# Gated cross-attention kernel, second attention layer: pad and constant set-up on the Pool engine, RMS-norm statistics, square-sum scratch, and a transpose wait

A Trainium2 kernel in raw Bass, reviewed for correctness before it was run.

## The reference

~~~python
import numpy as np
import jax
import jax.numpy as jnp
def _softmax(x, axis=-1):
    return jax.nn.softmax(x, axis=axis)
def _gelu(x):
    return jax.nn.gelu(x, approximate=True)
def _silu(x):
    return jax.nn.silu(x)
def _sigmoid(x):
    return jax.nn.sigmoid(x)
def _layernorm(x, axis=-1, eps=1e-05):
    m = jnp.mean(x, axis=axis, keepdims=True)
    v = jnp.var(x, axis=axis, keepdims=True)
    return (x - m) / jnp.sqrt(v + eps)
def _scatter_add(tgt, idx, src, axis=0):
    return tgt.at[idx].add(src)
def _segment_sum(src, seg, n):
    return jax.ops.segment_sum(src, seg, n)
kernel_name = 'mk_flamingo_gated_d2_seqx_r8_b66513'
def setup_inputs(seed: int=0):
    np.random.seed(seed)
    _w = jnp.asarray
    def _rec_inputs():
        import jax
        import jax.numpy as jnp
        _rk = jax.random.key(seed)
        x = -0.0003929 + 0.9999 * jax.random.normal(jax.random.fold_in(_rk, 1), (4, 256, 512), jnp.float32)
        _lenS = 256 - jax.random.randint(jax.random.fold_in(_rk, 7), (4,), 0, max(1, 256 // 4) + 1, jnp.int32)
        _lenS2 = 64 - jax.random.randint(jax.random.fold_in(_rk, 8), (4,), 0, max(1, 64 // 4) + 1, jnp.int32)
        _ctx_4096P = jax.random.normal(jax.random.fold_in(_rk, 11), (4, 16, 512), jnp.float32)
        _ctx_4096c = jax.random.dirichlet(jax.random.fold_in(_rk, 511), 0.3 * jnp.ones((16,), jnp.float32), (4, 64))
        _ctx_4096t = jnp.einsum('bsk,bkd->bsd', _ctx_4096c, _ctx_4096P)
        _ctx_4096t = _ctx_4096t * jax.lax.rsqrt(jnp.mean(jnp.square(_ctx_4096t)) + 1e-12) * 0.953939
        ctx_4096 = 2.81802e-05 + 1.00001 * (_ctx_4096t + 0.3 * jax.random.normal(jax.random.fold_in(_rk, 611), (4, 64, 512), jnp.float32))
        _g = jax.random.normal(jax.random.fold_in(_rk, 9001), (2, 2), jnp.float32)
        _g = jnp.sign(_g) * jnp.maximum(jnp.abs(_g), 1.0) + (_g == 0) * 1.0
        g_xattn = _g[0]
        g_ffn = _g[1]
        return (x, ctx_4096, g_xattn, g_ffn)
    x, ctx_4096, g_xattn, g_ffn = _rec_inputs()
    def _L0_xattn_setup():
        import jax, jax.numpy as jnp
        import numpy as np
        HID = 512
        NHEAD = 32
        NKV = 8
        HDIM = 128
        G = NHEAD // NKV
        key = jax.random.key(seed)
        ks = jax.random.split(key, 6)
        s = 0.02
        B, L = (2, 256)
        return {'query': jax.random.normal(ks[0], (B, L, HID), jnp.float32), 'kv': jax.random.normal(ks[1], (B, L, HID), jnp.float32), 'Wq': jax.random.normal(ks[2], (HID, NHEAD * HDIM), jnp.float32) * s, 'bq': jnp.zeros((NHEAD * HDIM,), jnp.float32), 'Wkv': jax.random.normal(ks[3], (HID, 2 * NKV * HDIM), jnp.float32) * s, 'bkv': jnp.zeros((2 * NKV * HDIM,), jnp.float32), 'Wo': jax.random.normal(ks[4], (NHEAD * HDIM, HID), jnp.float32) * s, 'bo': jnp.zeros((HID,), jnp.float32)}
    _L0_xattn_all = _L0_xattn_setup()
    _L0_xattn_in = {k: v for k, v in _L0_xattn_all.items() if k in ('Wq', 'bq', 'Wkv', 'bkv', 'Wo', 'bo')}
    del _L0_xattn_all
    def _L0_ffn_setup():
        import jax, jax.numpy as jnp
        import numpy as np
        H = 512
        I = 1376
        B, S = (2, 256)
        key = jax.random.key(seed)
        k1, k2, k3 = jax.random.split(key, 3)
        x = jax.random.normal(k1, (B, S, H), dtype=jnp.float32)
        w_gate_up = jax.random.normal(k2, (2 * I, H), dtype=jnp.float32) * 0.02
        w_down = jax.random.normal(k3, (H, I), dtype=jnp.float32) * 0.02
        return {'x': x, 'w_gate_up': w_gate_up, 'w_down': w_down}
    _L0_ffn_all = _L0_ffn_setup()
    _L0_ffn_in = {k: v for k, v in _L0_ffn_all.items() if k in ('w_gate_up', 'w_down')}
    del _L0_ffn_all
    def _L1_xattn_setup():
        import jax, jax.numpy as jnp
        import numpy as np
        HEADS = 32
        KV_HEADS = 8
        HEAD_DIM = 128
        EPS = 1e-06
        def rms_norm(x, w):
            var = jnp.mean(jnp.square(x.astype(jnp.float32)), axis=-1, keepdims=True)
            return (x.astype(jnp.float32) * jax.lax.rsqrt(var + EPS)).astype(x.dtype) * w
        key = jax.random.key(seed)
        ks = jax.random.split(key, 6)
        bsz, n_lat, seq, hidden = (8, 64, 512, 512)
        return {'latents': jax.random.normal(ks[0], (bsz, n_lat, hidden), jnp.float32), 'context': jax.random.normal(ks[1], (bsz, seq, hidden), jnp.float32), 'Wq': jax.random.normal(ks[2], (hidden, HEADS * HEAD_DIM), jnp.float32) * 0.02, 'Wk': jax.random.normal(ks[3], (hidden, KV_HEADS * HEAD_DIM), jnp.float32) * 0.02, 'Wv': jax.random.normal(ks[4], (hidden, KV_HEADS * HEAD_DIM), jnp.float32) * 0.02, 'Wo': jax.random.normal(ks[5], (HEADS * HEAD_DIM, hidden), jnp.float32) * 0.02, 'q_norm_w': jnp.ones((HEAD_DIM,), jnp.float32), 'k_norm_w': jnp.ones((HEAD_DIM,), jnp.float32)}
    _L1_xattn_all = _L1_xattn_setup()
    _L1_xattn_in = {k: v for k, v in _L1_xattn_all.items() if k in ('Wq', 'Wk', 'Wv', 'Wo', 'q_norm_w', 'k_norm_w')}
    del _L1_xattn_all
    def _L1_ffn_setup():
        import jax, jax.numpy as jnp
        import numpy as np
        N_EXPERTS = 28
        TOP_K = 2
        RANK = 8
        LORA_ALPHA = 16
        SCALING = LORA_ALPHA / RANK
        TEMP = 1.0
        key = jax.random.key(seed)
        ks = jax.random.split(key, 5)
        B, S, D_IN, D_OUT = (4, 256, 512, 512)
        x = jax.random.normal(ks[0], (B, S, D_IN), dtype=jnp.float32)
        base_W = jax.random.normal(ks[1], (D_OUT, D_IN), dtype=jnp.float32) * (1.0 / np.sqrt(D_IN))
        gate_W = jax.random.normal(ks[2], (N_EXPERTS, D_IN), dtype=jnp.float32) * (1.0 / np.sqrt(D_IN))
        lora_A = jax.random.normal(ks[3], (N_EXPERTS, RANK, D_IN), dtype=jnp.float32) * (1.0 / np.sqrt(D_IN))
        lora_B = jax.random.normal(ks[4], (N_EXPERTS, D_OUT, RANK), dtype=jnp.float32) * 0.01
        return {'x': x, 'base_W': base_W, 'gate_W': gate_W, 'lora_A': lora_A, 'lora_B': lora_B}
    _L1_ffn_all = _L1_ffn_setup()
    _L1_ffn_in = {k: v for k, v in _L1_ffn_all.items() if k in ('base_W', 'gate_W', 'lora_A', 'lora_B')}
    del _L1_ffn_all
    return {'x': x, 'ctx_4096': ctx_4096, 'g_xattn': g_xattn, 'g_ffn': g_ffn, 'L0_xattn_Wq': _L0_xattn_in['Wq'], 'L0_xattn_bq': _L0_xattn_in['bq'], 'L0_xattn_Wkv': _L0_xattn_in['Wkv'], 'L0_xattn_bkv': _L0_xattn_in['bkv'], 'L0_xattn_Wo': _L0_xattn_in['Wo'], 'L0_xattn_bo': _L0_xattn_in['bo'], 'L0_ffn_w_gate_up': _L0_ffn_in['w_gate_up'], 'L0_ffn_w_down': _L0_ffn_in['w_down'], 'L1_xattn_Wq': _L1_xattn_in['Wq'], 'L1_xattn_Wk': _L1_xattn_in['Wk'], 'L1_xattn_Wv': _L1_xattn_in['Wv'], 'L1_xattn_Wo': _L1_xattn_in['Wo'], 'L1_xattn_q_norm_w': _L1_xattn_in['q_norm_w'], 'L1_xattn_k_norm_w': _L1_xattn_in['k_norm_w'], 'L1_ffn_base_W': _L1_ffn_in['base_W'], 'L1_ffn_gate_W': _L1_ffn_in['gate_W'], 'L1_ffn_lora_A': _L1_ffn_in['lora_A'], 'L1_ffn_lora_B': _L1_ffn_in['lora_B']}
def reference(x, ctx_4096, g_xattn, g_ffn, L0_xattn_Wq, L0_xattn_bq, L0_xattn_Wkv, L0_xattn_bkv, L0_xattn_Wo, L0_xattn_bo, L0_ffn_w_gate_up, L0_ffn_w_down, L1_xattn_Wq, L1_xattn_Wk, L1_xattn_Wv, L1_xattn_Wo, L1_xattn_q_norm_w, L1_xattn_k_norm_w, L1_ffn_base_W, L1_ffn_gate_W, L1_ffn_lora_A, L1_ffn_lora_B):
    import jax
    import jax.numpy as jnp
    def _L0_xattn_ref(query, kv, Wq, bq, Wkv, bkv, Wo, bo):
        import jax, jax.numpy as jnp
        import numpy as np
        HID = 512
        NHEAD = 32
        NKV = 8
        HDIM = 128
        G = NHEAD // NKV
        B, L, _ = query.shape
        Lk = kv.shape[1]
        scale = jnp.asarray(1.0 / np.sqrt(HDIM), query.dtype)
        q = (query @ Wq + bq).reshape(B, L, NKV, G, HDIM)
        k_, v_ = jnp.split(kv @ Wkv + bkv, 2, axis=-1)
        k = k_.reshape(B, Lk, NKV, HDIM)
        v = v_.reshape(B, Lk, NKV, HDIM)
        scores = jnp.einsum('blkgd,bmkd->bkglm', q, k) * scale
        attn = jax.nn.softmax(scores, axis=-1)
        o = jnp.einsum('bkglm,bmkd->blkgd', attn, v).reshape(B, L, NHEAD * HDIM)
        return o @ Wo + bo
    def _L0_ffn_ref(x, w_gate_up, w_down):
        import jax, jax.numpy as jnp
        import numpy as np
        H = 512
        I = 1376
        B, S = (2, 256)
        gate_up = jnp.einsum('bsh,oh->bso', x, w_gate_up)
        d = gate_up.shape[-1] // 2
        h = jax.nn.silu(gate_up[..., :d]) * gate_up[..., d:]
        return jnp.einsum('bsi,hi->bsh', h, w_down)
    def _L1_xattn_ref(latents, context, Wq, Wk, Wv, Wo, q_norm_w, k_norm_w):
        import jax, jax.numpy as jnp
        import numpy as np
        HEADS = 32
        KV_HEADS = 8
        HEAD_DIM = 128
        EPS = 1e-06
        def rms_norm(x, w):
            var = jnp.mean(jnp.square(x.astype(jnp.float32)), axis=-1, keepdims=True)
            return (x.astype(jnp.float32) * jax.lax.rsqrt(var + EPS)).astype(x.dtype) * w
        bsz, q_len, hidden = latents.shape
        kv = jnp.concatenate([context, latents], axis=1)
        kv_len = kv.shape[1]
        groups = HEADS // KV_HEADS
        q = (latents @ Wq).reshape(bsz, q_len, HEADS, HEAD_DIM).transpose(0, 2, 1, 3)
        k = (kv @ Wk).reshape(bsz, kv_len, KV_HEADS, HEAD_DIM).transpose(0, 2, 1, 3)
        v = (kv @ Wv).reshape(bsz, kv_len, KV_HEADS, HEAD_DIM).transpose(0, 2, 1, 3)
        q = rms_norm(q, q_norm_w)
        k = rms_norm(k, k_norm_w)
        qg = q.reshape(bsz, KV_HEADS, groups, q_len, HEAD_DIM)
        scale = 1.0 / np.sqrt(HEAD_DIM)
        scores = jnp.einsum('bhgqd,bhkd->bhgqk', qg, k) * scale
        probs = jax.nn.softmax(scores.astype(jnp.float32), axis=-1).astype(q.dtype)
        out = jnp.einsum('bhgqk,bhkd->bhgqd', probs, v)
        out = out.reshape(bsz, HEADS, q_len, HEAD_DIM).transpose(0, 2, 1, 3)
        out = out.reshape(bsz, q_len, HEADS * HEAD_DIM)
        return out @ Wo
    def _L1_ffn_ref(x, base_W, gate_W, lora_A, lora_B):
        import jax, jax.numpy as jnp
        import numpy as np
        N_EXPERTS = 28
        TOP_K = 2
        RANK = 8
        LORA_ALPHA = 16
        SCALING = LORA_ALPHA / RANK
        TEMP = 1.0
        B, S, D_in = x.shape
        xf = x.reshape(B * S, D_in)
        base = xf @ base_W.T
        logits = xf @ gate_W.T
        top_vals, top_idx = jax.lax.top_k(logits, TOP_K)
        top_probs = jax.nn.softmax(top_vals / TEMP, axis=-1)
        N = xf.shape[0]
        gate_full = jnp.zeros((N, N_EXPERTS), dtype=xf.dtype).at[jnp.arange(N)[:, None], top_idx].add(top_probs)
        h = jnp.einsum('nd,erd->ner', xf, lora_A)
        h = h * (gate_full * SCALING)[:, :, None]
        lora_out = jnp.einsum('ner,eor->no', h, lora_B)
        out = base + lora_out
        return out.reshape(B, S, -1)
    x = x + jnp.tanh(g_xattn[0]) * _L0_xattn_ref(_layernorm(x, axis=-1), ctx_4096, L0_xattn_Wq, L0_xattn_bq, L0_xattn_Wkv, L0_xattn_bkv, L0_xattn_Wo, L0_xattn_bo)
    x = x + jnp.tanh(g_ffn[0]) * _L0_ffn_ref(_layernorm(x, axis=-1), L0_ffn_w_gate_up, L0_ffn_w_down)
    x = x + jnp.tanh(g_xattn[1]) * _L1_xattn_ref(_layernorm(x, axis=-1), ctx_4096, L1_xattn_Wq, L1_xattn_Wk, L1_xattn_Wv, L1_xattn_Wo, L1_xattn_q_norm_w, L1_xattn_k_norm_w)
    x = x + jnp.tanh(g_ffn[1]) * _L1_ffn_ref(_layernorm(x, axis=-1), L1_ffn_base_W, L1_ffn_gate_W, L1_ffn_lora_A, L1_ffn_lora_B)
    return x
_drawn_inputs = setup_inputs
def setup_inputs(seed=0):
    import zlib
    import numpy as np
    out = dict(_drawn_inputs(seed))
    spreads = {'g_ffn': (-1.0, 0.2),
     'L0_xattn_bq': (0.0, 0.8),
     'L0_xattn_bkv': (0.0, 0.1),
     'L0_xattn_bo': (0.0, 0.1),
     'L1_xattn_q_norm_w': (1.0, 0.6),
     'L1_xattn_k_norm_w': (1.0, 0.6)}
    factors = {'L0_xattn_Wq': 3.45}
    for name, (base, spread) in spreads.items():
        noise = np.random.default_rng([zlib.crc32(name.encode()), seed]).standard_normal(out[name].shape)
        drawn = base * np.exp(spread * noise) if base else spread * noise
        out[name] = jnp.asarray(drawn.astype(out[name].dtype))
    for name, factor in factors.items():
        out[name] = (out[name] * factor).astype(out[name].dtype)
    return out
~~~

## The kernel before

This version failed with a data race:

~~~text
RaceCondition: Serialization hazard (Pool instruction with Q7 core 0 writing SBUF partitions 64-79 then Pool instruction with Q7 core 4 writing SBUF partitions 64-79): the earlier instruction is Pool instruction #228 and engine Pool is only synchronized with Pool instructions through #224 when the current instruction issues; two Q7 cores both reading, or both writing, the same 16 SBUF partitions at the same time can corrupt data and hang the Pool engine (seen on trn2 hardware). Make the Pool engine wait for the earlier instruction's completion before it issues the current one.
Earlier instruction:
I-3377 :  PL Memset out=[dt.float32@pT1_lo_set+198656:[[3072, 64], [1, 1024]]] mode=Const constant=0  update:S[a1_pad_zero]++1
Current instruction:
I-3378 :  PL Memset out=[dt.float32@ssk_set:[[3, 128], [1, 3]]] mode=Const constant=1065353216  update:S[a1_pad_zero]++1
~~~

Parts that the change does not touch are left out, as marked.

~~~python
import concourse.bass as bass
from concourse import mybir
from contextlib import ExitStack
F32 = mybir.dt.float32
F32R = mybir.dt.float32r
ALU = mybir.AluOpType
ACT = mybir.ActivationFunctionType
AX = mybir.AxisListType
PART = 128
BATCH, SEQ, HID = 4, 256, 512
CTX = 64
CH = HID // PART
NT = BATCH * SEQ // PART
HD = 128
NKV = 8
GH = 4
INNER = 1376
IC = 11
ILAST = INNER - (IC - 1) * PART
NEXP, RANK = 28, 8
LR = NEXP * RANK
LN_EPS, RMS_EPS = 1e-5, 1e-6
SCALE = float(HD) ** -0.5
LORA_SCALE = 16.0 / RANK
# ... lines 25 to 30 left out
KVRING = 0
class Kernel:
    pass
def load_phase(nc, k, sem):
# ... lines 35 to 39 left out
    with nc.Block() as block:
        @block.sync
        def _(sp):
            sp.dma_start(k.x[:, :, :], k.d["x"].rearrange("(t p) c -> p t c", p=PART)).then_inc(in_x, 16)
            sp.dma_start(k.gate_raw[:, :], k.d["gates"].to_broadcast([PART, 4])).then_inc(in_small, 16)
            sp.dma_start(k.bo[:, :], k.d["bo"].to_broadcast([PART, HID])).then_inc(in_small, 16)
            sp.dma_start(k.normw[:, :], k.d["normw"]).then_inc(in_small, 16)
            sp.dma_start(k.raw_q[:, 0:CH * BATCH * CTX], k.d["ctxT"]).then_inc(in_ctx, 16)
            sp.wait_ge(in_x, 16)
        @block.gpsimd
        def _(pool):
            pool.memset(k.ident[:, :], 0.0).then_inc(ident0, 1)
            pool.memset(k.minus_half[:, :], -0.5)
            pool.wait_ge(ident0, 1)
            pool.affine_select(out=k.ident[:, :], in_=k.ident[:, :], compare_op=ALU.not_equal, fill=1.0,
                               base=0, pattern=[[-1, PART]], channel_multiplier=1).then_inc(ident, 1)
            pool.wait_ge(ctx_hi, 1)
            pool.tensor_tensor(k.ctxT[1][:, :], k.raw_q[:, 0:CH * BATCH * CTX], f(k.ctxT[0][:, :]),
                               ALU.subtract).then_inc(ctx_lo, 1)
            pool.wait_ge(ident, 1)
        @block.scalar
        def _(act):
            act.wait_ge(in_small, 48)
            act.activation(k.gate[:, :], k.gate_raw[:, :], ACT.Tanh).then_inc(gates, 1)
            act.wait_ge(gates, 1)
            act.activation(k.gbo[:, :], k.bo[:, :], ACT.Copy, scale=k.gate[:, 0:1])
        @block.vector
        def _(dve):
            dve.wait_ge(in_ctx, 16)
            dve.tensor_copy(k.ctxT[0][:, :], k.raw_q[:, 0:CH * BATCH * CTX]).then_inc(ctx_hi, 1)
            dve.memset(k.ones_f[:, :], 1.0).then_inc(ones_set, 1)
            dve.wait_ge(ones_set, 1)
            dve.tensor_copy(k.ones[:, :], k.ones_f[:, :])
            dve.wait_ge(in_small, 48)
            dve.tensor_tensor(k.qkw[:, :], k.normw[:, 0:1], k.normw[:, 1:2], ALU.mult)
            dve.wait_ge(ctx_lo, 1)
def ln_phase(nc, k, count, add_bo=False):
    stats, mv, ms, rstd, xn_ready, tr_full, xn_hi, tr_free, bo_added = k.ln_sems
    N, M = NT * count, count
    with nc.Block() as block:
        def lo(dve, t):
            dve.wait_ge(xn_hi, N + t + 1)
            dve.tensor_tensor(k.xnT[1][:, :, t * PART:(t + 1) * PART],
                              k.bank[t % 4][:, :].rearrange("p (c q) -> p c q", c=CH),
                              f(k.xnT[0][:, :, t * PART:(t + 1) * PART]), ALU.subtract).then_inc(tr_free, 1)
        @block.vector
        def _(dve):
            for t in range(NT):
                dve.bn_stats(k.ln_st[:, t, :], k.x[:, t, :]).then_inc(stats, 1)
            for t in range(NT):
                dve.wait_ge(stats, N + t + 1)
                dve.bn_aggr(k.ln_mv[:, t, :], k.ln_st[:, t, :]).then_inc(mv, 1)
            for t in range(NT):
                if t == 0:
                    dve.wait_ge(rstd, M + 1)
                if t >= 4:
                    dve.wait_ge(tr_full, N + t - 3)
                dve.tensor_scalar(k.xn_tok[:, t % 4, :], k.x[:, t, :], k.ln_mv[:, t, 0:1], k.ln_rs[:, t:t + 1],
                                  ALU.subtract, ALU.mult).then_inc(xn_ready, 1)
                if t >= 2:
                    lo(dve, t - 2)
# ... lines 101 to 103 left out
        def _(pool):
            pool.wait_ge(mv, N + NT)
            pool.tensor_scalar(k.ln_rs[:, :], k.ln_mv[:, :, 1], LN_EPS, None, ALU.add).then_inc(ms, 1)
            pool.wait_ge(ms, M + 1)
            pool.tensor_tensor(k.ln_rs[:, :], k.ln_rs[:, :], k.minus_half[:, 0:NT], ALU.pow).then_inc(rstd, 1)
            if add_bo:
                for t in range(NT):
                    pool.wait_ge(xn_ready, N + t + 1)
                    pool.tensor_tensor(k.x[:, t, :], k.x[:, t, :], k.gbo[:, :], ALU.add).then_inc(bo_added, 1)
                pool.wait_ge(bo_added, NT)
        @block.tensor
# ... lines 115 to 131 left out
def attn0_phase(nc, k, sem):
# ... lines 133 to 143 left out
    CONV = {"kv": 2, "q": 4, "o": 4}
    KVW = CH * 2 * HD
# ... lines 146 to 156 left out
    with nc.Block() as block:
# ... lines 158 to 178 left out
        def _(pool):
# ... lines 180 to 191 left out
            def body(g, nxt):
                sched = {0: [("kv", 0), ("kv", 1)], 1: [("q", 0)], 2: [("q", 1)], 3: [("q", 2)], 4: [("q", 3)],
                         5: [("o", 0), ("o", 1)], 6: [("o", 2)], 7: [("o", 3)]}
                for t in range(NT):
                    pool.wait_ge(p_rec, NT * g + t + 1)
                    p = heads(k.p0[:, t % 4, :])
                    pool.tensor_tensor(p, p, k.rinv0[:, t % 4, :].unsqueeze(2).to_broadcast([PART, GH, CTX]),
                                       ALU.mult).then_inc(p_ready, 1)
                    if nxt:
                        for kind, i in sched[t]:
# ... lines 202 to 214 left out
        def _(dve):
# ... lines 216 to 227 left out
            def kv_lo_evac(n, g):
                dve.wait_ge(prep_hi, n + 1)
                bank = ring(KVRING)
                for j in range(2):
                    last = dve.scalar_tensor_tensor(
                        out=k.kvT[1][:, j, :], in0=bank[:, j * 256:(j + 1) * 256], scalar=k.bias[:, GH + j:GH + j + 1],
                        in1=f(k.kvT[0][:, j, :]), op0=ALU.add, op1=ALU.subtract)
                last.then_inc(prep_free, 1)
            def body(g, nxt):
# ... lines 237 to 255 left out
                for s in range(NT + 3):
                    n = NT * g + s
                    if s < NT:
                        S = s_view(s_bank[s % 2])
# ... lines 260 to 265 left out
                    if 1 <= s <= NT:
                        dve.wait_ge(p_exp, n)
                        dve.tensor_reduce(k.sum0[:, s % 2, :], heads(k.p0[:, (s - 1) % 4, :]), AX.X, ALU.add)\
                           .then_inc(p_sum, 1)
                        dve.wait_ge(p_sum, n)
# ... lines 271 to 278 left out
                    if s >= 3:
                        t = s - 3
                        dve.wait_ge(o_full, n - 2)
                        dve.scalar_tensor_tensor(out=k.x[:, t, :], in0=o_bank[t % 2][:, :], scalar=k.gate[:, 0:1],
                                                 in1=k.x[:, t, :], op0=ALU.mult, op1=ALU.add).then_inc(x_done, 1)
                    if nxt and s in (0, 1, 3):
                        conv({0: "kv", 1: "q", 3: "o"}[s], g + 1)
# ... lines 286 to 336 left out
        def _(pe):
            def room(n, always=False):
                pe.wait_ge(prep_free, n - 2)
            def kv_proj(n, g, first=False):
# ... lines 341 to 343 left out
                for j in range(2):
                    for c in range(CH):
                        cols = slice(j * HD, (j + 1) * HD)
                        last = mm3(pe, ring(KVRING)[:, j * 256:(j + 1) * 256], [w[:, c, cols] for w in wkv4],
                                   [w[:, c, :] for w in ctx4], c == 0, c == CH - 1)
                last.then_inc(prep_full, 1)
            def body(g, nxt):
# ... lines 351 to 353 left out
                for j in range(8):
                    c, hp = divmod(j, 2)
                    room(base + WK0 + j) if j >= 2 else None
                    for h in range(2):
                        last = mm3(pe, ring(1 + WK0 + j)[:, h * 256:(h + 1) * 256],
# ... lines 359 to 416 left out
def ffn0_phase(nc, k, sem):
# ... lines 418 to 423 left out
    STEPS = [(half, i) for half in range(2) for i in range(IC)]
    raws = [k.raw_kv, k.raw_gu1]
    DN = [(k.raw_q, 0, 4), (k.raw_o, 4, 8), (k.raw_q, 8, 11)]
# ... lines 427 to 435 left out
    with nc.Block() as block:
# ... lines 437 to 481 left out
        def _(dve):
# ... lines 483 to 496 left out
            for n, (half, i) in enumerate(STEPS):
# ... lines 498 to 503 left out
                dve.scalar_tensor_tensor(out=k.f_a[p, s, :], in0=k.f_tanh[p, s, :], scalar=1.0, in1=gate_bank[s][p, :],
                                         op0=ALU.add, op1=ALU.mult).then_inc(a_done, 1)
                dve.wait_ge(a_done, n + 1)
                if n >= 2:
                    dve.wait_ge(h_lo, n - 1)
                dve.scalar_tensor_tensor(out=k.f_h[p, s, :], in0=k.f_a[p, s, :], scalar=0.5, in1=up_bank[s][p, :],
                                         op0=ALU.mult, op1=ALU.mult).then_inc(h_done, 1)
                if i == IC - 1:
                    for j in range(4):
                        dve.wait_ge(o_full, 4 * half + j + 1)
                        t = 4 * half + j
                        dve.scalar_tensor_tensor(out=k.x[:, t, :], in0=o_bank[j][:, :], scalar=k.gate[:, 2:3],
                                                 in1=k.x[:, t, :], op0=ALU.mult, op1=ALU.add).then_inc(x_done, 1)
            dve.wait_ge(x_done, 8)
        @block.scalar
# ... lines 519 to 541 left out
                    for c in range(CH):
                        last = mm3(pe, bank[0:w, :], [v[:, c, j * w:(j + 1) * w] for v in wg],
                                   [v[:, c, half * 512:(half + 1) * 512] for v in k.xnT], c == 0, c == CH - 1)
                last.then_inc(gu_full, 1)
                if i == IC - 1:
                    if half == 0:
                        pe.wait_ge(dn_lo, len(DN))
                    for j in range(4):
                        if half == 1:
                            pe.wait_ge(x_done, j + 1)
                        for m in range(IC):
                            p = slice(0, width(m))
                            if j == 0:
                                pe.wait_ge(h_lo, IC * half + m + 1)
                            last = mm3(pe, o_bank[j][:, :], [v[p, m, j * PART:(j + 1) * PART] for v in k.hT],
                                       [v[p, m, :] for v in k.w_dn], m == 0, m == IC - 1)
                        last.then_inc(o_full, 1)
def attn1_buffers(k, scope, sb, pair):
    k.w_q, k.w_kv, k.w_o = pair(scope, "w1q", [CH, GH * HD]), pair(scope, "w1kv", [CH, 2 * HD]), pair(scope, "w1o", [GH, HID])
    k.qT = pair(scope, "qT1", [2, GH, PART])
    k.kT = pair(scope, "kT1", [BATCH, SEQ + CTX])
    k.v = pair(scope, "v1", [BATCH, 3, HD])
    k.pT = pair(scope, "pT1", [3, GH, SEQ])
    k.oT = pair(scope, "oT1", [GH, SEQ])
    k.q_raw, k.k_raw = sb(scope, "q_raw", [2, GH * HD]), sb(scope, "k_raw", [3, HD])
    k.p1 = sb(scope, "p1", [2, GH, SEQ + CTX])
    k.dump = sb(scope, "dump", [HD])
    k.ssk, k.rk = sb(scope, "ssk", [3]), sb(scope, "rk", [3])
    k.ssq, k.rq, k.mx, k.nb, k.rs, k.rinv = (sb(scope, n, [2 * GH]) for n in ("ssq", "rq", "mx", "nb", "rs", "rinv"))
def attn1_phase(nc, k, sem):
    def sems(*names):
        return [sem("a1_" + n) for n in names]
    q_in, kv_in, o_in, q_whi, kv_whi, o_whi, q_wlo, kv_wlo, o_wlo = sems(
        "q_in", "kv_in", "o_in", "q_whi", "kv_whi", "o_whi", "q_wlo", "kv_wlo", "o_wlo")
    kv_full, kv_hi, kv_split, cx_full, cx_hi, cx_split = sems("kv_full", "kv_hi", "kv_split", "cx_full", "cx_hi", "cx_split")
    q_full, q_copied, pv_full, pv_hi, pv_split, d_full, x_added = sems(
        "q_full", "q_copied", "pv_full", "pv_hi", "pv_split", "d_full", "x_added")
    t_full, t_hi, t_split, kt_full, kt_hi, kt_split, qt_full, qt_hi, qt_split = sems(
        "t_full", "t_hi", "t_split", "kt_full", "kt_hi", "kt_split", "qt_full", "qt_hi", "qt_split")
    ssk_ready, rk_ms, rk_ready, k_scaled, ssq_ready, rq_ms, rq_ready = sems(
        "ssk", "rk_ms", "rk", "k_scaled", "ssq", "rq_ms", "rq")
    s_full, mx_ready, nb_ready, exp_done, rinv_ready, p_scaled, pad_zero = sems(
        "s_full", "mx", "nb", "exp", "rinv", "p_scaled", "pad_zero")
    CONV = {"kv": 2, "q": 4, "o": 4}
    KEYS = SEQ + CTX
    bx, by = k.bank[4:6], k.bank[6:8]
    PAIRS = [(0, 0), (1, 0), (0, 1), (1, 1)]
    ctx4 = [w[:, :].rearrange("p (c n) -> p c n", c=CH) for w in k.ctxT]
    flat = {"kv": [w[:, :, :].rearrange("p a b -> p (a b)") for w in k.w_kv],
            "q": [w[:, :, :].rearrange("p a b -> p (a b)") for w in k.w_q],
            "o": [w[:, :, :].rearrange("p a b -> p (a b)") for w in k.w_o]}
    cols = {"kv": CH * 2 * HD, "q": CH * GH * HD, "o": GH * HID}
    raw = {"kv": k.raw_kv, "q": k.raw_q, "o": k.raw_o}
    arrived = {"kv": kv_in, "q": q_in, "o": o_in}
# ... lines 596 to 612 left out
        with eng.Fori(1, NKV - 1) as g:
            body(g, False, True)
        body(NKV - 1, False, False)
        tail(NKV * BATCH)
    with nc.Block() as block:
        @block.sync
        def _(sp):
            for kind, src in (("kv", "w1kv"), ("q", "w1q"), ("o", "w1o")):
                sp.dma_start(raw[kind][:, 0:cols[kind]], k.d[src][0:PART, :]).then_inc(arrived[kind], 16)
            with sp.Fori(1, NKV) as g:
                for kind, src in (("o", "w1o"), ("kv", "w1kv"), ("q", "w1q")):
                    sp.wait_ge(wlo[kind], g * CONV[kind])
                    sp.dma_start(raw[kind][:, 0:cols[kind]], k.d[src][bass.ts(g, PART), :]).then_inc(arrived[kind], 16)
        @block.gpsimd
        def _(pool):
            def w_lo(kind, g):
                n = cols[kind] // CONV[kind]
                pool.wait_ge(whi[kind], g + 1)
                for i in range(CONV[kind]):
                    s = slice(i * n, (i + 1) * n)
                    pool.tensor_tensor(flat[kind][1][:, s], raw[kind][:, s], f(flat[kind][0][:, s]),
                                       ALU.subtract).then_inc(wlo[kind], 1)
            def body(g, first, nxt):
                for b in range(BATCH):
                    n = BATCH * g + b
                    pool.wait_ge(ssk_ready, n + 1)
                    pool.tensor_scalar(k.rk[:, :], k.ssk[:, :], 1.0 / HD, RMS_EPS, ALU.mult, ALU.add).then_inc(rk_ms, 1)
                    pool.wait_ge(rk_ms, n + 1)
                    pool.tensor_tensor(k.rk[:, :], k.rk[:, :], k.minus_half[:, 0:3], ALU.pow).then_inc(rk_ready, 1)
                    pool.wait_ge(ssq_ready, n + 1)
                    pool.tensor_scalar(k.rq[:, :], k.ssq[:, :], HD * RMS_EPS, None, ALU.add).then_inc(rq_ms, 1)
                    pool.wait_ge(rq_ms, n + 1)
                    pool.tensor_tensor(k.rq[:, :], k.rq[:, :], k.minus_half[:, 0:8], ALU.pow).then_inc(rq_ready, 1)
                    if b == 0:
                        w_lo("o", g)
                    if b == BATCH - 1 and nxt:
                        w_lo("kv", g + 1)
                        w_lo("q", g + 1)
            pool.memset(f(k.v[0][64:PART, :, 2, :]), 0.0)
            pool.memset(f(k.v[1][64:PART, :, 2, :]), 0.0)
            pool.memset(f(k.pT[0][64:PART, 2, :, :]), 0.0)
            pool.memset(f(k.pT[1][64:PART, 2, :, :]), 0.0).then_inc(pad_zero, 1)
            pool.memset(k.ssk[:, :], 1.0).then_inc(pad_zero, 1)
            w_lo("kv", 0)
            w_lo("q", 0)
            loop(pool, body, lambda n: None)
        @block.vector
        def _(dve):
            def w_hi(kind, g):
                dve.wait_ge(arrived[kind], 16 * g + 16)
                dve.tensor_copy(flat[kind][0][:, :], raw[kind][:, 0:cols[kind]]).then_inc(whi[kind], 1)
            def t_lo(n, b, j):
                hp, kt = divmod(j, 3)
                p = slice(0, 64 if kt == 2 else PART)
                dve.wait_ge(t_hi, 6 * (n - 1) + j + 1)
                dve.tensor_tensor(k.pT[1][p, kt, 2 * hp:2 * hp + 2, :],
                                  x_bank(b, "t", j)[p, :].rearrange("p (h q) -> p h q", h=2),
                                  f(k.pT[0][p, kt, 2 * hp:2 * hp + 2, :]), ALU.subtract).then_inc(t_split, 1)
            def pv_lo(n, b, hp):
                dve.wait_ge(pv_hi, 2 * (n - 1) + hp + 1)
                dve.tensor_tensor(k.oT[1][:, 2 * hp:2 * hp + 2, :],
                                  y_bank(b, "pv", hp)[:, :].rearrange("p (h q) -> p h q", h=2),
                                  f(k.oT[0][:, 2 * hp:2 * hp + 2, :]), ALU.subtract).then_inc(pv_split, 1)
            def x_add(n, b, j):
                t = 2 * ((b - 1) % BATCH) + j
                dve.wait_ge(d_full, 2 * (n - 1) + j + 1)
                dve.scalar_tensor_tensor(out=k.x[:, t, :], in0=y_bank(b, "d", j)[:, :], scalar=k.gate[:, 1:2],
                                         in1=k.x[:, t, :], op0=ALU.mult, op1=ALU.add).then_inc(x_added, 1)
            def q_squares(n, b, tile):
                dve.wait_ge(q_copied, 2 * n + tile + 1)
                for h in range(GH):
                    q = k.q_raw[:, tile, h * HD:(h + 1) * HD]
                    last = dve.tensor_tensor_reduce(k.dump[:, :], q, q, 1.0, 0.0, ALU.mult, ALU.add,
                                                    k.ssq[:, tile * GH + h:tile * GH + h + 1])
                if tile == 1:
                    last.then_inc(ssq_ready, 1)
            def row_max(n, j):
                dve.wait_ge(s_full, 4 * n + j + 1)
                dve.tensor_reduce(k.mx[:, stat(j)], s_pair(j), AX.X, ALU.max).then_inc(mx_ready, 1)
                if j == 0:
                    dve.wait_ge(rq_ready, n + 1)
                dve.wait_ge(mx_ready, 4 * n + j + 1)
                dve.scalar_tensor_tensor(out=k.nb[:, stat(j)], in0=k.mx[:, stat(j)], scalar=-1.0, in1=k.rq[:, stat(j)],
                                         op0=ALU.mult, op1=ALU.mult).then_inc(nb_ready, 1)
            def scale_p(n, j):
                tile, hp = PAIRS[j]
                dve.wait_ge(exp_done, 4 * n + j + 1)
                dve.reciprocal(k.rinv[:, stat(j)], k.rs[:, stat(j)]).then_inc(rinv_ready, 1)
                dve.wait_ge(rinv_ready, 4 * n + j + 1)
                for h in (2 * hp, 2 * hp + 1):
                    last = dve.tensor_scalar(k.p1[:, tile, h, :], k.p1[:, tile, h, :],
                                             k.rinv[:, tile * GH + h:tile * GH + h + 1], None, ALU.mult)
                last.then_inc(p_scaled, 1)
            def body(g, first, nxt):
                for b in range(BATCH):
                    n, prev = BATCH * g + b, not (first and b == 0)
                    dve.wait_ge(kv_hi, n + 1)
                    bank = y_bank(b, "kv")[:, :].rearrange("p (t n) -> p t n", t=2)
                    dve.tensor_tensor(k.v[1][:, b, 0:2, :], bank[:, :, HD:2 * HD], f(k.v[0][:, b, 0:2, :]),
                                      ALU.subtract).then_inc(kv_split, 1)
                    if b % 2 == 0:
                        dve.wait_ge(cx_hi, 2 * g + b // 2 + 1)
                        for i in range(2):
                            last = dve.tensor_tensor(k.v[1][0:64, b + i, 2, :],
                                                     y_bank(b, "cx")[64 * i:64 * i + 64, HD:2 * HD],
                                                     f(k.v[0][0:64, b + i, 2, :]), ALU.subtract)
                        last.then_inc(cx_split, 1)
                    nk = 3 if b % 2 == 0 else 2
                    for i in range(nk):
                        last = dve.tensor_tensor_reduce(k.dump[:, :], k.k_raw[:, i, :], k.k_raw[:, i, :], 1.0, 0.0,
                                                        ALU.mult, ALU.add, k.ssk[:, i:i + 1])
                    last.then_inc(ssk_ready, 1)
                    if prev:
                        t_lo(n, b, 0)
                        t_lo(n, b, 1)
                    dve.wait_ge(rk_ready, n + 1)
                    for i in range(nk):
                        last = dve.tensor_scalar(k.k_raw[:, i, :], k.k_raw[:, i, :], k.rk[:, i:i + 1], None, ALU.mult)
                    last.then_inc(k_scaled, 1)
                    q_squares(n, b, 0)
                    if prev:
                        t_lo(n, b, 2)
                        t_lo(n, b, 3)
                    q_squares(n, b, 1)
                    if b == BATCH - 1 and nxt:
                        w_hi("kv", g + 1)
                        w_hi("q", g + 1)
                    if prev:
                        t_lo(n, b, 4)
                        t_lo(n, b, 5)
                    dve.wait_ge(kt_hi, n + 1)
                    bank = x_bank(b, "k")
                    last = dve.scalar_tensor_tensor(out=k.kT[1][:, b, 0:SEQ], in0=bank[:, 0:SEQ], scalar=k.qkw[:, 0:1],
                                                    in1=f(k.kT[0][:, b, 0:SEQ]), op0=ALU.mult, op1=ALU.subtract)
                    if b % 2 == 0:
                        last = dve.scalar_tensor_tensor(
                            out=k.kT[1][:, b:b + 2, SEQ:KEYS], in0=bank[:, SEQ:SEQ + 128].rearrange("p (b k) -> p b k", b=2),
                            scalar=k.qkw[:, 0:1], in1=f(k.kT[0][:, b:b + 2, SEQ:KEYS]), op0=ALU.mult, op1=ALU.subtract)
                    last.then_inc(kt_split, 1)
                    for tile in range(2):
# ... lines 753 to 772 left out
            def tail(n):
# ... lines 774 to 779 left out
                dve.wait_ge(x_added, 2 * n)
            dve.wait_ge(pad_zero, 2)
            w_hi("kv", 0)
            w_hi("q", 0)
            loop(dve, body, tail)
        @block.scalar
        def _(act):
# ... lines 787 to 796 left out
            def body(g, first, nxt):
                for b in range(BATCH):
                    n, prev = BATCH * g + b, not (first and b == 0)
                    act.wait_ge(kv_full, n + 1)
                    bank = y_bank(b, "kv")[:, :].rearrange("p (t n) -> p t n", t=2)
                    act.activation(k.k_raw[:, 0:2, :], bank[:, :, 0:HD], ACT.Copy)
                    act.activation(k.v[0][:, b, 0:2, :], bank[:, :, HD:2 * HD], ACT.Copy).then_inc(kv_hi, 1)
                    if b % 2 == 0:
                        act.wait_ge(cx_full, 2 * g + b // 2 + 1)
                        act.activation(k.k_raw[:, 2, :], y_bank(b, "cx")[:, 0:HD], ACT.Copy)
                        for i in range(2):
                            last = act.activation(k.v[0][0:64, b + i, 2, :],
                                                  y_bank(b, "cx")[64 * i:64 * i + 64, HD:2 * HD], ACT.Copy)
                        last.then_inc(cx_hi, 1)
                    for j in range(6):
# ... lines 812 to 818 left out
                    bank = x_bank(b, "k")
                    last = act.activation(k.kT[0][:, b, 0:SEQ], bank[:, 0:SEQ], ACT.Copy, scale=k.qkw[:, 0:1])
                    if b % 2 == 0:
                        last = act.activation(k.kT[0][:, b:b + 2, SEQ:KEYS],
                                              bank[:, SEQ:SEQ + 128].rearrange("p (b k) -> p b k", b=2),
                                              ACT.Copy, scale=k.qkw[:, 0:1])
                    last.then_inc(kt_hi, 1)
                    for tile in range(2):
# ... lines 827 to 831 left out
                            pv_evac(n, b, tile)
                    for j, (tile, hp) in enumerate(PAIRS):
                        act.wait_ge(nb_ready, 4 * n + j + 1)
                        for h in (2 * hp, 2 * hp + 1):
                            i = tile * GH + h
                            last = act.activation(k.p1[:, tile, h, :], s_pair(j)[:, h % 2, :], ACT.Exp,
                                                  bias=k.nb[:, i:i + 1], scale=k.rq[:, i:i + 1],
                                                  accum_out=k.rs[:, i:i + 1])
                        last.then_inc(exp_done, 1)
            def tail(n):
                for j in range(6):
                    t_evac(n, 0, j)
                for hp in range(2):
                    pv_evac(n, 0, hp)
            act.wait_ge(pad_zero, 2)
            loop(act, body, tail)
        @block.tensor
        def _(pe):
            def turn(n, b, j):
                hp, kt = divmod(j, 3)
                if kt == 0:
                    pe.wait_ge(p_scaled, 4 * (n - 1) + 2 * (hp + 1))
                if j < 2:
                    pe.wait_ge(qt_split, 2 * n - 1 + j)
                else:
                    pe.wait_ge(t_split, 6 * (n - 1) + j - 1)
                rows = 64 if kt == 2 else PART
                for hh in range(2):
                    for tile in range(2):
                        last = pe.transpose(x_bank(b, "t", j)[0:rows, (2 * hh + tile) * PART:(2 * hh + tile + 1) * PART],
                                            k.p1[:, tile, 2 * hp + hh, kt * PART:kt * PART + rows], k.ident[:, :])
                last.then_inc(t_full, 1)
            def p_v(n, b, hp, alone=False):
                pb = (b - 1) % BATCH
                pe.wait_ge(t_split, 6 * (n - 1) + 3 * (hp + 1))
                if not alone:
                    pe.wait_ge(q_copied, 2 * n + hp + 1)
                for kt in range(3):
                    last = mm3(pe, y_bank(b, "pv", hp)[:, :], [w[:, pb, kt, :] for w in k.v],
                               [w[:, kt, 2 * hp:2 * hp + 2, :] for w in k.pT], kt == 0, kt == 2)
                last.then_inc(pv_full, 1)
            def out(n, b, j):
                pe.wait_ge(pv_split, 2 * n)
                for h in range(GH):
                    last = mm3(pe, y_bank(b, "d", j)[:, :], [w[:, h, j * PART:(j + 1) * PART] for w in k.oT],
                               [w[:, h, :] for w in k.w_o], h == 0, h == GH - 1)
                last.then_inc(d_full, 1)
            def scores(n, b, j):
                tile, hp = PAIRS[j]
                if j == 0:
                    pe.wait_ge(kt_split, n + 1)
                    pe.wait_ge(qt_split, 2 * n + 2)
                if not (isinstance(n, int) and 4 * n + j < 2):
# ... lines 885 to 889 left out
            def body(g, first, nxt):
                for b in range(BATCH):
# ... lines 892 to 932 left out
                    for i in range(nk):
                        last = pe.transpose(x_bank(b, "k")[:, i * PART:(i + 1) * PART], k.k_raw[:, i, :], k.ident[:, :])
                    last.then_inc(kt_full, 1)
                    for tile in range(2):
# ... lines 937 to 941 left out
                        for h in range(GH):
                            last = pe.transpose(x_bank(b, "q", tile)[:, h * PART:(h + 1) * PART],
                                                k.q_raw[:, tile, h * HD:(h + 1) * HD], k.ident[:, :])
                        last.then_inc(qt_full, 1)
                        if prev:
# ... lines 947 to 957 left out
            def tail(n):
# ... lines 959 to 963 left out
                for j in range(2):
                    out(n, 0, j)
            pe.wait_ge(pad_zero, 2)
            loop(pe, body, tail)
def ffn1_buffers(k, scope, sb, pair):
# ... lines 969 to 976 left out
def ffn1_phase(nc, k, sem):
# ... lines 978 to 985 left out
    with nc.Block() as block:
# ... lines 987 to 1014 left out
        def _(dve):
# ... lines 1016 to 1029 left out
            for s in range(NT + 2):
                if s < NT:
# ... lines 1032 to 1034 left out
                    link(dve.max(k.top[:, u, :], logits))
                    dve.tensor_scalar(k.gap[:, u, :], k.top[:, u, 1:2], k.top[:, u, 0:1], None, ALU.subtract)\
                       .then_inc(t_gap, 1)
                    link(dve.max_index(k.idx[:, u, :], k.top[:, u, :], logits))
                    link(dve.tensor_copy(k.idxf[:, u, :], k.idx[:, u, 0:2]))
                    dve.wait_ge(exp_done, s + 1)
                    link(dve.tensor_scalar(k.pr[:, u, 0:1], k.eg[:, u, :], 1.0, 1.0 / LORA_SCALE, ALU.add, ALU.mult))
                    link(dve.reciprocal(k.pr[:, u, 1:2], k.pr[:, u, 0:1]))
                    link(dve.tensor_tensor(k.pr[:, u, 2:3], k.pr[:, u, 1:2], k.eg[:, u, :], ALU.mult))
                    dve.tensor_scalar(k.ga[:, u, :], k.iota[:, :], k.idxf[:, u, 0:1], k.pr[:, u, 1:2],
                                      ALU.is_equal, ALU.mult)
                    link(dve.tensor_scalar(k.gb[:, u, :], k.iota[:, :], k.idxf[:, u, 1:2], k.pr[:, u, 2:3],
                                           ALU.is_equal, ALU.mult))
                    link(dve.tensor_tensor(k.gm[:, u, :], k.ga[:, u, :], k.gb[:, u, :], ALU.add))
                    if s >= 2:
                        dve.wait_ge(t_full, s - 1)
                    dve.tensor_tensor(k.hg[:, u, :].rearrange("p (e r) -> p e r", r=RANK),
                                      k.ag[:, u, 0:LR].rearrange("p (e r) -> p e r", r=RANK),
                                      k.gm[:, u, :].unsqueeze(2).to_broadcast([PART, NEXP, RANK]),
                                      ALU.mult).then_inc(hg_done, 1)
                if 1 <= s <= NT:
                    u = (s - 1) % 2
# ... lines 1057 to 1060 left out
                if s >= 2:
                    t = s - 2
                    dve.wait_ge(o_full, t + 1)
                    dve.scalar_tensor_tensor(out=k.x[:, t, :], in0=o_bank[t % 3][:, :], scalar=k.gate[:, 3:4],
                                             in1=k.x[:, t, :], op0=ALU.mult, op1=ALU.add).then_inc(x_done, 1)
        @block.scalar
        def _(act):
# ... lines 1068 to 1116 left out
def build(nc, d, out, phases=("attn0", "ffn0", "attn1", "ffn1")):
    k = Kernel()
    k.d = d
    with ExitStack() as stack:
        def sem(name):
            return stack.enter_context(nc.semaphore(name))
        def sb(scope, name, shape, dtype=F32):
            return scope.enter_context(nc.sbuf_tensor(name, [PART] + shape, dtype))
# ... lines 1125 to 1132 left out
        k.gate_raw, k.gate = sb(stack, "gate_raw", [4]), sb(stack, "gate", [4])
        k.normw, k.qkw = sb(stack, "normw", [2]), sb(stack, "qkw", [1])
        k.raw_q, k.raw_o = sb(stack, "raw_q", [GH * HID]), sb(stack, "raw_o", [GH * HID])
        k.raw_kv = sb(stack, "raw_kv", [CH * 2 * HD + GH + 2])
        k.psum = stack.enter_context(nc.psum_tensor("psum", [PART, 8 * 512], F32))
        k.bank = [k.psum[:, n * 512:(n + 1) * 512] for n in range(8)]
# ... lines 1139 to 1142 left out
        def ln(add_bo=False):
            with ExitStack() as scope:
                k.xn_tok = sb(scope, f"xn_tok{len(calls)}", [4, HID])
                ln_phase(nc, k, len(calls), add_bo)
                calls.append(None)
        with ExitStack() as outer:
            k.bo, k.gbo = sb(outer, "bo", [HID]), sb(outer, "gbo", [HID])
            load_phase(nc, k, sem)
            ln(add_bo=True)
        if "attn0" in phases:
            with ExitStack() as scope:
                k.w_q, k.w_o = pair(scope, "w0q", [GH * HID]), pair(scope, "w0o", [GH * HID])
                k.w_kv = pair(scope, "w0kv", [CH * 2 * HD])
                k.bias, k.bq_rep = sb(scope, "bias", [GH + 2]), pair(scope, "bq_rep", [PART])
                k.bqk = sb(scope, "bqk", [BATCH, GH, CTX], F32R)
# ... lines 1158 to 1186 left out
def layouts(inputs):
# ... lines 1188 to 1191 left out
    def by_group(w):
        return np.ascontiguousarray(w.reshape(NKV, GH, HD, w.shape[1]).transpose(0, 2, 1, 3)).reshape(NKV * HD, -1)
    def kv_by_group(wk, wv):
        w = np.stack([wk, wv], 0).reshape(2, CH, PART, NKV, HD)
        return np.ascontiguousarray(w.transpose(3, 2, 1, 0, 4)).reshape(NKV * PART, -1)
    wkv, bkv = a["L0_xattn_Wkv"], a["L0_xattn_bkv"]
    half = NKV * HD
    biases = np.concatenate([a["L0_xattn_bq"].reshape(NKV, GH, HD).transpose(0, 2, 1),
                             bkv.reshape(2, NKV, HD).transpose(1, 2, 0)], 2).reshape(NKV * HD, GH + 2)
    gu = a["L0_ffn_w_gate_up"]
    chunks = []
# ... lines 1203 to 1206 left out
    return {
# ... lines 1208 to 1210 left out
        "bo": a["L0_xattn_bo"].reshape(1, HID),
        "normw": np.stack([a["L1_xattn_q_norm_w"], a["L1_xattn_k_norm_w"]], 1),
        "w0q": by_group(a["L0_xattn_Wq"].T),
        "w0kv": np.concatenate([kv_by_group(wkv[:, :half], wkv[:, half:]), biases], 1),
        "w0o": by_group(a["L0_xattn_Wo"]),
        "w_gu": np.concatenate(chunks, 1),
        "w_down": wd,
        "w1q": np.ascontiguousarray(a["L1_xattn_Wq"].reshape(CH, PART, NKV, GH * HD).transpose(2, 1, 0, 3)).reshape(NKV * PART, -1),
        "w1kv": kv_by_group(a["L1_xattn_Wk"], a["L1_xattn_Wv"]),
        "w1o": by_group(a["L1_xattn_Wo"]),
# ... lines 1221 to 1224 left out
def kernel(**inputs):
# ... lines 1226 to 1231 left out
    for name, a in layouts(inputs).items():
        a = _np.ascontiguousarray(a)
        arrays[f"in_{name}"] = a
        d[name] = nc.dram_tensor(f"in_{name}", a.shape, _mybir.dt.from_np(a.dtype), kind="ExternalInput").ap()
    out = nc.dram_tensor("out_x", (BATCH * SEQ, HID), F32, kind="ExternalOutput").ap()
# ... lines 1237 to 1240 left out
~~~

## The change

The version orders the Pool engine's 64-partition pad clears before its full-height set-up writes, so that no two Q7 cores write the same partitions together. RMS-norm epsilon moves into a small constant tile, and both Pool statistics become plain tensor-plus-tensor adds. The factor sqrt(HD) that the K norm then lacks is folded once into the combined norm weight `qkw`. Each square-sum also gets its own scratch row, and PE repeats its wait for the pads before every probability transpose.

~~~diff
--- before.py
+++ after.py
@@ -70,9 +70,10 @@
             dve.memset(k.ones_f[:, :], 1.0).then_inc(ones_set, 1)
             dve.wait_ge(ones_set, 1)
             dve.tensor_copy(k.ones[:, :], k.ones_f[:, :])
             dve.wait_ge(in_small, 48)
-            dve.tensor_tensor(k.qkw[:, :], k.normw[:, 0:1], k.normw[:, 1:2], ALU.mult)
+            dve.scalar_tensor_tensor(out=k.qkw[:, :], in0=k.normw[:, 0:1], scalar=float(HD) ** 0.5, in1=k.normw[:, 1:2],
+                                     op0=ALU.mult, op1=ALU.mult)
             dve.wait_ge(ctx_lo, 1)
 def ln_phase(nc, k, count, add_bo=False):
     stats, mv, ms, rstd, xn_ready, tr_full, xn_hi, tr_free, bo_added = k.ln_sems
     N, M = NT * count, count
@@ -564,9 +565,9 @@
     k.pT = pair(scope, "pT1", [3, GH, SEQ])
     k.oT = pair(scope, "oT1", [GH, SEQ])
     k.q_raw, k.k_raw = sb(scope, "q_raw", [2, GH * HD]), sb(scope, "k_raw", [3, HD])
     k.p1 = sb(scope, "p1", [2, GH, SEQ + CTX])
-    k.dump = sb(scope, "dump", [HD])
+    k.dump, k.rms_eps = sb(scope, "dump", [2 * GH + 3, HD]), sb(scope, "rms_eps", [2 * GH])
     k.ssk, k.rk = sb(scope, "ssk", [3]), sb(scope, "rk", [3])
     k.ssq, k.rq, k.mx, k.nb, k.rs, k.rinv = (sb(scope, n, [2 * GH]) for n in ("ssq", "rq", "mx", "nb", "rs", "rinv"))
 def attn1_phase(nc, k, sem):
     def sems(*names):
@@ -635,13 +636,13 @@
             def body(g, first, nxt):
                 for b in range(BATCH):
                     n = BATCH * g + b
                     pool.wait_ge(ssk_ready, n + 1)
-                    pool.tensor_scalar(k.rk[:, :], k.ssk[:, :], 1.0 / HD, RMS_EPS, ALU.mult, ALU.add).then_inc(rk_ms, 1)
+                    pool.tensor_tensor(k.rk[:, :], k.ssk[:, :], k.rms_eps[:, 0:3], ALU.add).then_inc(rk_ms, 1)
                     pool.wait_ge(rk_ms, n + 1)
                     pool.tensor_tensor(k.rk[:, :], k.rk[:, :], k.minus_half[:, 0:3], ALU.pow).then_inc(rk_ready, 1)
                     pool.wait_ge(ssq_ready, n + 1)
-                    pool.tensor_scalar(k.rq[:, :], k.ssq[:, :], HD * RMS_EPS, None, ALU.add).then_inc(rq_ms, 1)
+                    pool.tensor_tensor(k.rq[:, :], k.ssq[:, :], k.rms_eps[:, :], ALU.add).then_inc(rq_ms, 1)
                     pool.wait_ge(rq_ms, n + 1)
                     pool.tensor_tensor(k.rq[:, :], k.rq[:, :], k.minus_half[:, 0:8], ALU.pow).then_inc(rq_ready, 1)
                     if b == 0:
                         w_lo("o", g)
@@ -651,8 +652,10 @@
             pool.memset(f(k.v[0][64:PART, :, 2, :]), 0.0)
             pool.memset(f(k.v[1][64:PART, :, 2, :]), 0.0)
             pool.memset(f(k.pT[0][64:PART, 2, :, :]), 0.0)
             pool.memset(f(k.pT[1][64:PART, 2, :, :]), 0.0).then_inc(pad_zero, 1)
+            pool.wait_ge(pad_zero, 1)
+            pool.memset(k.rms_eps[:, :], HD * RMS_EPS)
             pool.memset(k.ssk[:, :], 1.0).then_inc(pad_zero, 1)
             w_lo("kv", 0)
             w_lo("q", 0)
             loop(pool, body, lambda n: None)
@@ -681,9 +684,9 @@
             def q_squares(n, b, tile):
                 dve.wait_ge(q_copied, 2 * n + tile + 1)
                 for h in range(GH):
                     q = k.q_raw[:, tile, h * HD:(h + 1) * HD]
-                    last = dve.tensor_tensor_reduce(k.dump[:, :], q, q, 1.0, 0.0, ALU.mult, ALU.add,
+                    last = dve.tensor_tensor_reduce(k.dump[:, tile * GH + h, :], q, q, 1.0, 0.0, ALU.mult, ALU.add,
                                                     k.ssq[:, tile * GH + h:tile * GH + h + 1])
                 if tile == 1:
                     last.then_inc(ssq_ready, 1)
             def row_max(n, j):
@@ -718,9 +721,9 @@
                                                      f(k.v[0][0:64, b + i, 2, :]), ALU.subtract)
                         last.then_inc(cx_split, 1)
                     nk = 3 if b % 2 == 0 else 2
                     for i in range(nk):
-                        last = dve.tensor_tensor_reduce(k.dump[:, :], k.k_raw[:, i, :], k.k_raw[:, i, :], 1.0, 0.0,
+                        last = dve.tensor_tensor_reduce(k.dump[:, 2 * GH + i, :], k.k_raw[:, i, :], k.k_raw[:, i, :], 1.0, 0.0,
                                                         ALU.mult, ALU.add, k.ssk[:, i:i + 1])
                     last.then_inc(ssk_ready, 1)
                     if prev:
                         t_lo(n, b, 0)
@@ -854,8 +857,9 @@
                 if j < 2:
                     pe.wait_ge(qt_split, 2 * n - 1 + j)
                 else:
                     pe.wait_ge(t_split, 6 * (n - 1) + j - 1)
+                pe.wait_ge(pad_zero, 2)
                 rows = 64 if kt == 2 else PART
                 for hh in range(2):
                     for tile in range(2):
                         last = pe.transpose(x_bank(b, "t", j)[0:rows, (2 * hh + tile) * PART:(2 * hh + tile + 1) * PART],
~~~

## The check

The check is the build for the chip, then a run in the instruction-level simulator with its race detector on. The run must end, and the outputs must be finite and agree with the reference within bounds. The ways it can end:

A. it passes
B. a data race: two accesses to the same memory (SBUF, PSUM or DRAM) that nothing orders, a PSUM bank conflict among them
C. a semaphore race: a wait that different increments can meet, or an increment or clear that is not ordered with a wait and can change what the wait sees
D. deadlock or hang: instructions wait on each other for ever, whether the build finds the cycle, the simulator stops, or the run times out
E. NaN or inf turns up in an output or on the way
F. wrong values: finite, but they differ from the reference by more than the check allows
G. a read of memory that was never written or still holds another tile's data, or an access out of bounds
H. the build refuses the kernel: no space, an operand or instruction that the hardware rules do not allow, or a check of the builder such as low-precision accumulation
I. the chip stops the program with an error

## The review, before the run

**Pool set-up order (the old race).** The four pad clears start at partition 64, so cores 0-3 write partitions 64-127. The next memset covers all 128 partitions, with core 4 on 64-79.
- `pool.wait_ge(pad_zero, 1)` now stands between them. It waits for the last pad clear, #228.
- The tool counts synchronization as a prefix ("through #224"), so this wait covers #225 to #228.
- The clears among themselves use the same cores on the same partitions.
- `rms_eps`, `ssk` and every later Pool operation shown in this phase start at partition 0 and span 128 partitions. Core k therefore stays on its own sixteen, the ownership stated in the Trainium skill's GPSIMD Engine Reference.

**`pad_zero` counts.** There are two increments, one on the `pT[1]` clear and one on the `ssk` memset.
- Pool's wait for 1 can be met only by the first, because the second is issued after that wait.
- DVE, ACT and PE wait for 2, which needs both.
- The new `pe.wait_ge(pad_zero, 2)` in `turn` repeats a wait that PE passed before its loop. Nothing shown clears the semaphore, so it costs time and cannot block.

**`rms_eps`.** Pool alone writes and reads it. Its memset has no increment, but the following `ssk` memset does.
- DVE waits for `pad_zero` 2 before `w_hi("kv", 0)`, and Pool waits for `whi` before `w_lo`. Pool is thus synchronized past both memsets before the first read.
- Slices `[:, 0:3]` and `[:, :]` match `ssk` [128,3] and `ssq` [128,8].

**`ssk`, `rk`, `ssq`, `rq` in flight.**
- DVE overwrites `ssk` only after it waited for `rk_ready`, which follows Pool's read.
- Pool rewrites `rk` only after the next `ssk_ready`, which follows DVE's reads of `rk`.
- `rq` is rewritten after the next `ssq_ready`. DVE's `scale_p` waits for `exp_done`, which puts ACT's reads first, assuming the omitted lines call it for all four pairs.
- On odd b, `ssk[:, 2]` keeps a finite older value that nothing uses.

**Scratch rows.** `q_squares` writes rows 0-7 and the K squares write rows 8-10 of eleven. A row is used again one or two batches later. By then DVE has waited for `rk_ready` and `rq_ready`, each of which follows its own earlier increment.

**Numerics.**
- Old `rk` was (s/128 + eps)^-0.5. New `rk` is (s + 128 eps)^-0.5, smaller by sqrt(128).
- `qkw` gains `float(HD) ** 0.5`. Both halves of `kT` apply `qkw` exactly once: ACT by `scale=k.qkw[:, 0:1]`, DVE by `scalar=k.qkw[:, 0:1]`. The product is unchanged.
- `rq` was already (ssq + 128 eps)^-0.5, which carries the attention scale. It is unchanged.
- Softmax still uses `nb = -mx * rq`, consistent with `scale=rq`.

**SBUF space.** `dump` grows from 512 to 5632 bytes per partition.
- The attention-1 tiles come to about 126,200 bytes.
- Persistent tiles (`x`, `xnT`, `ctxT`, raw buffers, small ones) come to about 79,700 bytes, with the omitted declarations estimated.
- The total is near 206,000 bytes against the about 208 KiB usable in the Trainium skill's SBUF — State Buffer page. About 7 KB remains.

**Operands.** `scalar_tensor_tensor` with an immediate scalar is already used for `nb`. Both inputs are columns of `normw`, starting at partition 0, read after `in_small` 48. The Pool add is an ordinary fp32 `tensor_tensor`.

**Weight ring.** DVE overwrites `w_kv` and `w_q` for the next group after `kv_hi` and `q_copied` of the last batch, hence after PE's projections. DMA reuses the raw buffers only after `wlo` reaches `g * CONV[kind]`.

**Least trust.** The body of the attention-1 loop and the FFN-1 phase deserve the least. The old run was stopped at the pad set-up, so its report proves nothing about what follows, and some of the PE and DVE lines there are not shown. No open suspicion remains in the visible lines.

Chances: A 0.69, B 0.12, C 0.03, D 0.02, E 0.01, F 0.06, G 0.02, H 0.04, I 0.01.

Forecast: A.

## The result

The version passed the check.

## Why

**The reported pair is now ordered.** The earlier run decides what was wrong. It names the last pad clear, `pT1_lo_set+198656:[[3072, 64], [1, 1024]]`. Here 198656 = 64 × 3072 + 2 × 1024, so the clear starts at partition 64 and covers 64 partitions. Its core 0 therefore writes partitions 64-79. The next memset, `ssk_set:[[3, 128], [1, 3]]`, starts at partition 0, and its core 4 writes the same sixteen partitions. The two targets are different tensors, so an overlap of addresses was never the issue.

The new `pool.wait_ge(pad_zero, 1)` stands between the clears and the first full-height memset. When Pool issues that wait, only the `pT[1]` clear can have raised `pad_zero`. The second increment belongs to the `ssk` memset, which comes after the wait in Pool's own order. The pass shows that this order satisfies the detector.

Two slips would have broken it:
- With the `rms_eps` memset above the wait, the same core 0 against core 4 pair would appear with a new tensor name.
- A wait for 2 would stop Pool for ever, because Pool itself must issue the second increment later.

Neither was run.

**The other `pad_zero` waits still count right.** DVE, ACT and PE wait for 2, which needs both increments. `rms_eps` has no increment of its own. The `ssk` memset follows it on Pool, over the same partitions per core. DVE's wait for 2 precedes `w_hi("kv", 0)`, and Pool waits for `whi` before its first loop trip reads `rms_eps`.

**The scale is moved, not lost.** Old `rk` was (s/128 + eps)^-0.5. New `rk` is (s + 128 eps)^-0.5, smaller by sqrt(128) ≈ 11.31. `scalar=float(HD) ** 0.5` puts that factor into `qkw`. ACT's `scale=k.qkw[:, 0:1]` and DVE's `scalar=k.qkw[:, 0:1]` use the same tile, so the high and low halves of `kT` agree. Without the factor in `qkw`, every score of this layer would be about 11.3 times too small and the softmax far too flat. `rq` held 128 eps before and holds it now.

**Scratch and statistics.** `dump` rows 0-7 belong to the Q squares and rows 8-10 to the K squares, eleven in all, as `2 * GH + 3` allots. DVE comes back to a row only after `rk_ready` or `rq_ready`. Pool raises each of these only after an increment by DVE's own earlier reduce. `ssk` and `rk` are handed over by `ssk_ready` and `rk_ready` in turn. The larger `dump` fits, since the build accepted it.

**Not settled.** The earlier run stopped at the pad set-up, and no run shows the wait alone. The evidence therefore does not say whether the separate `dump` rows, the move from `tensor_scalar` to `tensor_tensor`, or the repeated `pe.wait_ge(pad_zero, 2)` in `turn` were needed. By the code shown, PE had already passed that wait before its loop.

## On a chip

The Trainium skill's "ScalarE: Activation LUTs" page reports errors of up to 165 ULP for the chip's `Exp` measured on inputs in [1,2), and up to 187 ULP computed from its tables over [-10,10]. The Pool order itself rests on a completion semaphore, which is the remedy the tool message asks for. Nothing shown covers a run of this version on a chip.

## The review in hindsight

The forecast was right. The deciding step was to read the old report as a conflict of Q7 cores over partitions, not of addresses: "Core k therefore stays on its own sixteen". With that, one wait between the 64-partition clears and the full-height memsets could be seen to order the reported pair; no run shows that wait without the other changes. The review then checked that this wait can be met only by the `pT[1]` clear.

The second useful step was to carry the factor sqrt(128) through both halves of `kT`, since a diff that alters a statistic and a weight together can easily lose a scale.

The space argument was a soft part whose conclusion proved right. The margin of "About 7 KB" rests on estimated declarations, and the review said so. The build confirmed that the kernel fits, not the number. The review also marked its one assumption about `scale_p` being called for all four pairs.

## What to carry to other kernels

On the Pool engine, check the start partition of each instruction against the earlier Pool instructions not yet waited for, as well as their addresses. When the start differs, another Q7 core can serve the same sixteen partitions, and if both instructions write there, or both read there, a wait on the earlier instruction's completion is needed even between unrelated tensors. Place that wait before the first instruction with the new start, and make sure its count needs no increment that the same engine issues later. When a normalization constant moves from one tile to another, write both formulas out and check that every consumer, high and low halves alike, applies the moved factor once.
